# Gathering the per-edge weights during the relation products, and deriving the expert weight slot from the expert number on the tensor engine

A Trainium2 kernel in raw Bass, reviewed for correctness before it was run.

## The reference

~~~python
import numpy as np
import jax
import jax.numpy as jnp
def _softmax(x, axis=-1):
    return jax.nn.softmax(x, axis=axis)
def _gelu(x):
    return jax.nn.gelu(x, approximate=True)
def _silu(x):
    return jax.nn.silu(x)
def _sigmoid(x):
    return jax.nn.sigmoid(x)
def _layernorm(x, axis=-1, eps=1e-05):
    m = jnp.mean(x, axis=axis, keepdims=True)
    v = jnp.var(x, axis=axis, keepdims=True)
    return (x - m) / jnp.sqrt(v + eps)
def _scatter_add(tgt, idx, src, axis=0):
    return tgt.at[idx].add(src)
def _segment_sum(src, seg, n):
    return jax.ops.segment_sum(src, seg, n)
kernel_name = 'mk_gnn_ffn_d1_gnn_r8_355786'
def setup_inputs(seed: int=0):
    np.random.seed(seed)
    _w = jnp.asarray
    def _rec_inputs():
        import jax
        import jax.numpy as jnp
        _gk = jax.random.key(seed)
        x = -6.415e-05 + 1 * jax.random.normal(jax.random.fold_in(_gk, 1), (1250, 1024), jnp.float32)
        _s = jax.random.randint(jax.random.fold_in(_gk, 2), (10000,), 0, 1250, jnp.int32)
        _d = jax.random.randint(jax.random.fold_in(_gk, 3), (10000,), 0, 1250, jnp.int32)
        _loop = jnp.arange(1250, dtype=jnp.int32)
        src = jnp.concatenate([_s, _d, _loop])
        dst = jnp.concatenate([_d, _s, _loop])
        _o = jnp.argsort(dst, stable=True)
        src = src[_o]
        dst = dst[_o]
        edge_type_8 = jax.random.randint(jax.random.fold_in(_gk, 12), (21250,), 0, 8, jnp.int32)
        return (x, src, dst, edge_type_8)
    x, src, dst, edge_type_8 = _rec_inputs()
    def _L0_gnn_setup():
        import jax, jax.numpy as jnp
        import numpy as np
        N, D, R, E = (1250, 1024, 8, 10000)
        def _rgcn(x, edge_index, edge_type, weight, root, bias):
            src, dst = (edge_index[0], edge_index[1])
            msgs = x[src]
            out = x @ root + bias
            n = x.shape[0]
            for r in range(weight.shape[0]):
                mask = (edge_type == r).astype(x.dtype)
                sums = jax.ops.segment_sum(msgs * mask[:, None], dst, num_segments=n)
                cnt = jax.ops.segment_sum(mask, dst, num_segments=n)
                mean = sums / jnp.maximum(cnt, 1.0)[:, None]
                out = out + mean @ weight[r]
            return out
        key = jax.random.key(seed)
        ks = jax.random.split(key, 8)
        s = 1.0 / np.sqrt(D)
        x = jax.random.normal(ks[0], (N, D), dtype=jnp.float32)
        edge_index = jax.random.randint(ks[1], (2, E), 0, N, dtype=jnp.int64)
        edge_type = jax.random.randint(ks[2], (E,), 0, R, dtype=jnp.int64)
        weight = jax.random.normal(ks[3], (R, D, D), dtype=jnp.float32) * s
        root = jax.random.normal(ks[4], (D, D), dtype=jnp.float32) * s
        bias = jnp.zeros((D,), dtype=jnp.float32)
        w_gate = jax.random.normal(ks[5], (2 * D, D), dtype=jnp.float32) * (1.0 / np.sqrt(2 * D))
        b_gate = jnp.zeros((D,), dtype=jnp.float32)
        return {'x': x, 'edge_index': edge_index, 'edge_type': edge_type, 'weight': weight, 'root': root, 'bias': bias, 'w_gate': w_gate, 'b_gate': b_gate}
    _L0_gnn_all = _L0_gnn_setup()
    _L0_gnn_in = {k: v for k, v in _L0_gnn_all.items() if k in ('weight', 'root', 'bias', 'w_gate', 'b_gate')}
    del _L0_gnn_all
    def _L0_ffn_setup():
        import jax, jax.numpy as jnp
        import numpy as np
        E, K, D, H = (8, 2, 1024, 256)
        B, S = (1, 1024)
        def _grouped_swiglu(x_sorted, counts, w1, w2, w3):
            if hasattr(jax.lax, 'ragged_dot'):
                gs = counts.astype(jnp.int32)
                h = jax.nn.silu(jax.lax.ragged_dot(x_sorted, w1, gs)) * jax.lax.ragged_dot(x_sorted, w3, gs)
                return jax.lax.ragged_dot(h, w2, gs)
            pos = jnp.arange(x_sorted.shape[0])
            eid = jnp.searchsorted(jnp.cumsum(counts), pos, side='right')
            out = jnp.zeros((x_sorted.shape[0], w2.shape[-1]), x_sorted.dtype)
            for e in range(w1.shape[0]):
                xm = jnp.where((eid == e)[:, None], x_sorted, 0.0)
                he = jax.nn.silu(xm @ w1[e]) * (xm @ w3[e])
                out = out + he @ w2[e]
            return out
        key = jax.random.key(seed)
        k0, k1, k2, k3, k4 = jax.random.split(key, 5)
        sD = 1.0 / np.sqrt(D)
        sH = 1.0 / np.sqrt(H)
        return {'hidden_states': jax.random.normal(k0, (B, S, D), jnp.float32), 'gate_w': jax.random.normal(k1, (E, D), jnp.float32) * sD, 'w1': jax.random.normal(k2, (E, D, H), jnp.float32) * sD, 'w2': jax.random.normal(k3, (E, H, D), jnp.float32) * sH, 'w3': jax.random.normal(k4, (E, D, H), jnp.float32) * sD}
    _L0_ffn_all = _L0_ffn_setup()
    _L0_ffn_in = {k: v for k, v in _L0_ffn_all.items() if k in ('gate_w', 'w1', 'w2', 'w3')}
    del _L0_ffn_all
    return {'x': x, 'src': src, 'dst': dst, 'edge_type_8': edge_type_8, 'L0_gnn_weight': _L0_gnn_in['weight'], 'L0_gnn_root': _L0_gnn_in['root'], 'L0_gnn_bias': _L0_gnn_in['bias'], 'L0_gnn_w_gate': _L0_gnn_in['w_gate'], 'L0_gnn_b_gate': _L0_gnn_in['b_gate'], 'L0_ffn_gate_w': _L0_ffn_in['gate_w'], 'L0_ffn_w1': _L0_ffn_in['w1'], 'L0_ffn_w2': _L0_ffn_in['w2'], 'L0_ffn_w3': _L0_ffn_in['w3']}
def reference(x, src, dst, edge_type_8, L0_gnn_weight, L0_gnn_root, L0_gnn_bias, L0_gnn_w_gate, L0_gnn_b_gate, L0_ffn_gate_w, L0_ffn_w1, L0_ffn_w2, L0_ffn_w3):
    import jax
    import jax.numpy as jnp
    def _L0_gnn_ref(x, edge_index, edge_type, weight, root, bias, w_gate, b_gate):
        import jax, jax.numpy as jnp
        import numpy as np
        N, D, R, E = (1250, 1024, 8, 10000)
        def _rgcn(x, edge_index, edge_type, weight, root, bias):
            src, dst = (edge_index[0], edge_index[1])
            msgs = x[src]
            out = x @ root + bias
            n = x.shape[0]
            for r in range(weight.shape[0]):
                mask = (edge_type == r).astype(x.dtype)
                sums = jax.ops.segment_sum(msgs * mask[:, None], dst, num_segments=n)
                cnt = jax.ops.segment_sum(mask, dst, num_segments=n)
                mean = sums / jnp.maximum(cnt, 1.0)[:, None]
                out = out + mean @ weight[r]
            return out
        u = _rgcn(x, edge_index, edge_type, weight, root, bias)
        z = jnp.concatenate([u, x], axis=1) @ w_gate + b_gate
        h = jnp.tanh(u) * z + x * (1.0 - z)
        return h
    def _L0_ffn_ref(hidden_states, gate_w, w1, w2, w3):
        import jax, jax.numpy as jnp
        import numpy as np
        E, K, D, H = (8, 2, 1024, 256)
        B, S = (1, 1024)
        def _grouped_swiglu(x_sorted, counts, w1, w2, w3):
            if hasattr(jax.lax, 'ragged_dot'):
                gs = counts.astype(jnp.int32)
                h = jax.nn.silu(jax.lax.ragged_dot(x_sorted, w1, gs)) * jax.lax.ragged_dot(x_sorted, w3, gs)
                return jax.lax.ragged_dot(h, w2, gs)
            pos = jnp.arange(x_sorted.shape[0])
            eid = jnp.searchsorted(jnp.cumsum(counts), pos, side='right')
            out = jnp.zeros((x_sorted.shape[0], w2.shape[-1]), x_sorted.dtype)
            for e in range(w1.shape[0]):
                xm = jnp.where((eid == e)[:, None], x_sorted, 0.0)
                he = jax.nn.silu(xm @ w1[e]) * (xm @ w3[e])
                out = out + he @ w2[e]
            return out
        x = hidden_states.reshape(-1, D)
        N = x.shape[0]
        scores = jax.nn.softmax(x @ gate_w.T, axis=-1)
        top_scores, sel = jax.lax.top_k(scores, K)
        sel_flat = sel.T.reshape(-1)
        scores_flat = top_scores.T.reshape(-1)
        order = jnp.argsort(sel_flat, stable=True)
        tok_sorted = order % N
        scores_sorted = scores_flat[order]
        counts = jnp.bincount(sel_flat, length=E)
        x_sorted = x[tok_sorted]
        y = _grouped_swiglu(x_sorted, counts, w1, w2, w3)
        weighted = y * scores_sorted[:, None]
        out = jnp.zeros((N, D), x.dtype).at[tok_sorted].add(weighted)
        return out.reshape(hidden_states.shape)
    edge_index = jnp.stack([src, dst])
    x = x + _L0_gnn_ref(_layernorm(x, axis=-1), edge_index, edge_type_8, L0_gnn_weight, L0_gnn_root, L0_gnn_bias, L0_gnn_w_gate, L0_gnn_b_gate)
    x = x + _L0_ffn_ref(_layernorm(x, axis=-1)[None], L0_ffn_gate_w, L0_ffn_w1, L0_ffn_w2, L0_ffn_w3)[0]
    return x
_drawn_inputs = setup_inputs
def setup_inputs(seed=0):
    import zlib
    import numpy as np
    out = dict(_drawn_inputs(seed))
    spreads = {'L0_gnn_bias': (0.0, 0.1), 'L0_gnn_b_gate': (0.0, 0.1)}
    factors = {}
    for name, (base, spread) in spreads.items():
        noise = np.random.default_rng([zlib.crc32(name.encode()), seed]).standard_normal(out[name].shape)
        drawn = base * np.exp(spread * noise) if base else spread * noise
        out[name] = jnp.asarray(drawn.astype(out[name].dtype))
    for name, factor in factors.items():
        out[name] = (out[name] * factor).astype(out[name].dtype)
    return out
~~~

## The kernel before

This version passed the check below.

Parts that the change does not touch are left out, as marked.

~~~python
import numpy as np
import concourse.bass as bass
from concourse import mybir
from contextlib import ExitStack
F32 = mybir.dt.float32
F32R = mybir.dt.float32r
BF16 = mybir.dt.bfloat16
I32 = mybir.dt.int32
U32 = mybir.dt.uint32
ALU = mybir.AluOpType
ACT = mybir.ActivationFunctionType
AX = mybir.AxisListType
P = 128
BANK = 512
EPS = 1e-5
GROUP = 2
def shapes(x, src, weight, w1, gate_w):
    s = {}
    s["N"], s["D"] = x.shape
    s["E"] = src.shape[0]
    s["R"] = weight.shape[0]
    s["X"], _, s["H"] = w1.shape
# ... lines 23 to 35 left out
def build_program(nc, x, src, dst, edge_type, weight, root, bias, w_gate, b_gate,
                  gate_w, w1, w2, w3, out):
    s = shapes(x, src, weight, w1, gate_w)
    N, D, R, X, H, NT, NP, KC, HC = (s[k] for k in ("N", "D", "R", "X", "H", "NT", "NP", "KC", "HC"))
    E, EFULL, EREST, ECOLS, ET, MT, MTE = (
        s[k] for k in ("E", "EFULL", "EREST", "ECOLS", "ET", "MT", "MTE"))
    LASTP = N - (NT - 1) * P
    HALF = D // 2
    assert ET % 4 == 0 and ECOLS >= EFULL + (EREST > 0) and HALF == BANK and D == 1024 and R == 8 and X == 8
    KEYS = NP * R
    KHI = KEYS // 256
    with ExitStack() as ctx:
        banks = ctx.enter_context(nc.psum_tensor("banks", [P, 8 * BANK], F32))
        psum = [banks[:, i * BANK:(i + 1) * BANK] for i in range(8)]
        def sem(name):
            return ctx.enter_context(nc.semaphore(name))
# ... lines 52 to 62 left out
        KB = 1024
        base = -(-nc.sbuf_base // 32) * 32
        LIMIT = nc.sbuf_base + nc.sbuf_bytes_remaining
        keep = Zone(base, 13 * KB // 2)
        OFF_T = base + 13 * KB // 2
        OFF_STAGE = OFF_T + 80 * KB
        OFF_YOUT = OFF_STAGE + 8 * KB
        OFF_W0 = OFF_YOUT + 8 * KB
        OFF_W1 = OFF_W0 + 32 * KB
        OFF_END = OFF_W1 + 32 * KB
# ... lines 73 to 85 left out
        def dram(name, shape, dt=F32):
            return nc.dram_tensor(name, shape, dt, kind="Internal").ap()
        Y = dram("Y", (R * NP, D))
        YX = dram("YX", (2, NP, D))
        INV = dram("INV", (KEYS, 1))
# ... lines 91 to 116 left out
        ones_f = z2t.put("ones_f", [P, ECOLS], F32)
        edge_tmp = z2t.put("edge_tmp", [P, ECOLS], I32)
        dlo = z2t.put("dlo", [P, ECOLS], F32)
        blk = z2t.put("blk", [P, ECOLS], F32)
        typ = z2t.put("typ", [P, ECOLS], F32)
        posf = z2t.put("posf", [P, ECOLS], F32)
        src_i = z2t.put("src_i", [P, ECOLS], I32)
        dst_i = z2t.put("dst_i", [P, ECOLS], I32)
        typ_i = z2t.put("typ_i", [P, ECOLS], I32)
        cnt_f = z2t.put("cnt_f", [P, 3, NT], F32)
        cnt_i = z2t.put("cnt_i", [P, 2, NT], I32)
        XA = 6
        x_first = nc.alloc_sbuf_tensor_at("x_first", [P, XA, D], F32, offset=OFF_W1)
# ... lines 130 to 133 left out
        def x_tile(j):
            return x_first[:, j] if j < XA else x_last[:, j - XA]
        LN_GROUPS = ((0, 1), (1, 2), (2, 3), (3, 4), (4, 6), (6, 8), (8, NT))
        xin = [sem(f"x_loaded{j}") for j in range(NT)]
# ... lines 138 to 144 left out
            sem("norm_ready"), sem("transposed"), sem("xhi_written"), sem("xlo_written"))
        var_ready, sqrt_ready = sem("var_ready"), sem("sqrt_ready")
        groups = [list(range(a, min(a + 3, NT))) for a in range(0, NT, 3)]
        stage = nc.alloc_sbuf_tensor_at("w_stage", [P, 2, 2, HALF], F32, offset=OFF_STAGE)
        w_early = nc.alloc_sbuf_tensor_at("w_early", [P, 2, 2, HALF], F32, offset=OFF_YOUT)
        yout = nc.alloc_sbuf_tensor_at("y_out", [P, 4, HALF], F32, offset=OFF_YOUT)
        whi = [nc.alloc_sbuf_tensor_at(f"whi{h}", [P, KC, HALF], F32R, offset=o)
               for h, o in enumerate((OFF_W0, OFF_W1))]
        wlo = [nc.alloc_sbuf_tensor_at(f"wlo{h}", [P, KC, HALF], F32R, offset=o + 16 * KB)
               for h, o in enumerate((OFF_W0, OFF_W1))]
        z2b = Zone(z2.at, LIMIT - z2.at)
        CPQ = 7
        SORT_R = ECOLS // (8 * CPQ)
        assert SORT_R * 8 * CPQ == ECOLS
        oh_lo = z2b.put("oh_lo", [P, CPQ, P], F32R)
        oh_val = z2b.put("oh_val", [P, CPQ, 2, ET], F32R)
        oh_khi = z2b.put("oh_khi", [P, CPQ, KHI], BF16)
        oh_klo = z2b.put("oh_klo", [P, CPQ, 256], BF16)
        placed = z2b.put("placed", [P, 2, ET], F32)
        placed_i = z2b.put("placed_i", [P, 3, ET], I32)
        tfl = z2b.put("tfl", [P, 4, ET], F32)
        inv = z2b.put("inv", [KHI, 256], F32)
        YB, PLACE_BANK, COUNT_BANK = 4, psum[6], psum[7]
        w_in = [sem(f"w_stage_loaded{i}") for i in range(2)]
        early_in = [sem(f"w_early_loaded{i}") for i in range(2)]
        def staged(r, h, q):
            if isinstance(r, int) and (r, h) == (0, 0):
                return (stage[:, q], w_in[q], 16) if q < 2 else (w_early[:, q - 2], early_in[q - 2], 16)
            return stage[:, q % 2], w_in[q % 2], 16 * (r * 4 + h * 2 + q // 2)
        w_hi, w_lo = sem("w_hi_written"), sem("w_lo_written")
        y_ready, y_evac = sem("y_ready"), sem("y_evacuated")
        y_out = [sem(f"y_stored{i}") for i in range(YB)]
        cols_ready, cols_used = sem("onehots_ready"), sem("onehots_used")
        acc_set, inv_ready, inv_out, key_ready = (
            sem("acc_set"), sem("inv_ready"), sem("inv_stored"), sem("keys_ready"))
        RANK_AFTER = ((0, NT - 1), (1, 3))
        FIRST_SPLITS, FIRST_LOADS = (3, 5, 7, 8), (4, 6, 8, 9)
        def w_rows(w, q, h):
            return w[2 * q * P:(2 * q + 2) * P, h * HALF:(h + 1) * HALF].rearrange("(k p) n -> p k n", p=P)
        with nc.Block() as block:
            @block.sync
            def _(sp):
                def load(r, h, q, first=False):
                    n = r * 8 + h * 4 + q
                    if not first:
                        sp.wait_ge(w_lo, n - 1)
                    w = (weight[bass.ds(r, 1)].rearrange("a k n -> (a k) n") if not isinstance(r, int)
                         else root if r == R else weight[r])
                    place, arrived, _ = staged(r, h, q)
                    sp.dma_start(place, w_rows(w, q, h)).then_inc(arrived, 16)
                def store(r, h, j):
                    m = r * 2 * NT + h * NT + j
                    sp.wait_ge(y_evac, m + 1)
                    sp.dma_start(Y[bass.ds(r * NP + j * P, P), h * HALF:(h + 1) * HALF],
                                 yout[:, (h * NT + j) % YB]).then_inc(y_out[(h * NT + j) % YB], 16)
                def load_x(*tiles):
# ... lines 201 to 233 left out
            def _(act):
# ... lines 235 to 241 left out
                def evacuate(r, h, j, first=False):
# ... lines 243 to 245 left out
                    if not (first and h * NT + j < YB):
                        act.wait_ge(y_out[slot], 16 * (r * (2 * NT // YB) + (h * NT + j) // YB))
                    nc.scalar.activation(yout[:, slot], psum[slot][:], ACT.Copy).then_inc(y_evac, 1)
                def root_of(g):
                    a, b = LN_GROUPS[g]
# ... lines 251 to 286 left out
            def _(dve):
# ... lines 288 to 424 left out
                step(v.tensor_scalar(inv[:], COUNT_BANK[0:KHI, 0:256], 1.0, None, ALU.max))
                v.reciprocal(inv[:], inv[:]).then_inc(inv_ready, 1)
                step(v.tensor_copy(placed_i[:, 0], placed[:, 1]))
                step(v.tensor_scalar(placed_i[:, 1], placed_i[:, 0], 3, None, ALU.arith_shift_right))
# ... lines 429 to 431 left out
                step(v.scalar_tensor_tensor(edge_row[:], tfl[:, 0], float(NP), placed[:, 0], ALU.mult, ALU.add))
                step(v.tensor_scalar(tfl[:, 1], iota[:, 0:ET], float(P), None, ALU.mult))
                step(v.memset(tfl[:, 2], 0.0))
                for j in range(1, NT):
# ... lines 436 to 438 left out
                step(v.scalar_tensor_tensor(tfl[:, 3], tfl[:, 2], float(P * R), placed[:, 1], ALU.mult, ALU.add))
                v.tensor_scalar(edge_key[:], tfl[:, 3], -float(R), 0.0, ALU.add, ALU.max).then_inc(key_ready, 1)
                with dve.Fori(1 + SORT_R, R - 1) as r:
                    relation(r, False)
                relation(R - 1, False)
            @block.gpsimd
            def _(pool):
                built = sem("built")
                nc.gpsimd.memset(ident[:], 0.0).then_inc(built, 1)
                nc.gpsimd.memset(tri[:], 1.0).then_inc(built, 1)
                pool.wait_ge(built, 2)
                nc.gpsimd.affine_select(out=ident[:], in_=ident[:], compare_op=ALU.not_equal, fill=1.0,
                                        base=0, pattern=[[-1, P]], channel_multiplier=1).then_inc(consts, 1)
                nc.gpsimd.affine_select(out=tri[:], in_=tri[:], compare_op=ALU.is_gt, fill=0.0,
                                        base=0, pattern=[[1, P]], channel_multiplier=-1).then_inc(consts, 1)
                nc.gpsimd.memset(ones[:], 1.0).then_inc(consts, 1)
                nc.gpsimd.iota(iota[:], pattern=[[1, 257]], base=0, channel_multiplier=0,
                               allow_small_or_imprecise_dtypes=True).then_inc(consts, 1)
                nc.gpsimd.iota(lanes[:], pattern=[[1, 1]], base=0, channel_multiplier=1,
                               allow_small_or_imprecise_dtypes=True).then_inc(consts, 1)
                pool.wait_ge(edges_set, 1)
                for tile, vec in ((src_i, src), (dst_i, dst), (typ_i, edge_type)):
                    pool.dma_start(tile[:, 0:EFULL], vec[0:EFULL * P].rearrange("(p c) -> p c", p=P)
                                   ).then_inc(edges_in, 16)
                    pool.dma_start(tile[0:EREST, EFULL:EFULL + 1],
                                   vec[EFULL * P:E].rearrange("(p c) -> p c", c=1)).then_inc(edges_in, 16)
                pool.wait_ge(inv_ready, 1)
                pool.dma_start(INV.rearrange("(a b) c -> a (b c)", b=256), inv[:]).then_inc(inv_out, 16)
                pool.wait_ge(inv_out, 16)
                pool.wait_ge(key_ready, 1)
                for j in range(NT):
                    pool.dma_start(acc[:, j * D:(j + 1) * D], bias.partition_broadcast(P)).then_inc(acc_set, 16)
                pool.wait_ge(acc_set, 16 * NT)
            @block.tensor
            def _(pe):
                def product(r, h, j, first=False):
                    m = r * 2 * NT + h * NT + j
                    slot = (h * NT + j) % YB
                    if first and h == 0:
                        pe.wait_ge(lo_done, 2 * (j + 1))
                    if not (first and h * NT + j < YB):
                        pe.wait_ge(y_evac, m + 1 - YB)
                    at = slice(j * P, (j + 1) * P)
                    for k in range(KC):
                        if j == 0 and k % 2 == 0:
                            pe.wait_ge(w_lo, r * 8 + h * 4 + k // 2 + 1)
                        pe.matmul(psum[slot][:], xhi[:, k, at], whi[h][:, k], start=(k == 0), stop=False)
                        pe.matmul(psum[slot][:], xhi[:, k, at], wlo[h][:, k], start=False, stop=False)
                        ins = pe.matmul(psum[slot][:], xlo[:, k, at], whi[h][:, k], start=False, stop=(k == KC - 1))
                    ins.then_inc(y_ready, 1)
                def columns(r, part, first=False, last=False):
                    pe.wait_ge(cols_ready, (r - 1) * 8 + part + 1)
                    for i in range(CPQ):
                        a, z = first and i == 0, last and i == CPQ - 1
                        pe.matmul(PLACE_BANK[:, 0:2 * ET], oh_lo[:, i],
                                  oh_val[:, i].rearrange("p a t -> p (a t)"), start=a, stop=z, skip_group_check=True)
                        ins = pe.matmul(COUNT_BANK[0:KHI, 0:256], oh_khi[:, i], oh_klo[:, i],
# ... lines 496 to 539 left out
        GR, HR, SR, SG = 5, 3, 8, 4
# ... lines 541 to 544 left out
        LAG_SPLIT, LAG_OUT = 3, 4
# ... lines 546 to 567 left out
        with nc.Block() as block:
            @block.sync
            def _(sp):
# ... lines 571 to 592 left out
                        load(g + 2, 0)
                        load(g + 2, 1)
                for i in range(2):
                    sp.wait_ge(y_out[i], 16 * 2 * NT)
            @block.gpsimd
            def _(pool):
                for t in range(ET):
                    if t >= GR:
                        pool.wait_ge(g_used, t - GR + 1)
                    nc.gpsimd.indirect_dma_start(
                        out=gath[:, t % GR], out_offset=None, in_=Y,
                        in_offset=bass.IndirectOffsetOnAxis(ap=edge_row[:, t:t + 1], axis=0)).then_inc(g_in[t % GR], 16)
                    nc.gpsimd.indirect_dma_start(
                        out=edge_w[:, t:t + 1], out_offset=None, in_=INV,
                        in_offset=bass.IndirectOffsetOnAxis(ap=edge_key[:, t:t + 1], axis=0)).then_inc(g_in[t % GR], 16)
            @block.scalar
            def _(act):
                def split_hi(g, q):
                    act.wait_ge(w_in[q % 2], 16 * (2 * (g - 1) + q // 2 + 1))
                    if q < 3:
                        act.wait_ge(w_free, 3 * (g - 1) + q + 1)
                    else:
                        act.wait_ge(y_ready, g * NT)
                    nc.scalar.activation(whi[0][:, 2 * q:2 * q + 2, :], stage[:, q % 2], ACT.Copy).then_inc(w_hi, 1)
                def edges_hi(t):
                    act.wait_ge(g_in[t % GR], 32 * (t // GR + 1))
                    if t >= HR:
                        act.wait_ge(g_used, t - HR + 1)
                    nc.scalar.activation(ghi[:, t % HR], gath[:, t % GR], ACT.Copy,
                                         scale=edge_w[:, t:t + 1]).then_inc(g_hi, 1)
                def evacuate(g, j):
                    act.wait_ge(y_ready, g * NT + j + 1)
                    if g * NT + j >= 2:
                        act.wait_ge(y_out[j % 2], 16 * (g * (NT // 2) + j // 2))
                    nc.scalar.activation(yout[:, j % 2], psum[j % 2][:], ACT.Copy).then_inc(y_evac, 1)
                for what, *n in steps():
                    if what == "edges":
                        edges_hi(*n)
# ... lines 631 to 635 left out
            def _(dve):
# ... lines 637 to 649 left out
                def edges_lo(t):
                    dve.wait_ge(g_hi, t + 1)
                    v.scalar_tensor_tensor(glo[:, t % GR], gath[:, t % GR], edge_w[:, t:t + 1],
                                           ghi[:, t % HR].bitcast(F32), ALU.mult, ALU.subtract).then_inc(g_lo, 1)
                def accumulate(n):
                    block_of = dve.value_load(tile_block[0:1, n * GROUP:n * GROUP + 1], min_val=0, max_val=NT - 1)
                    dve.wait_ge(g_used, GROUP * (n + 1))
                    if n:
# ... lines 658 to 730 left out
        LOGITS = psum[6]
# ... lines 732 to 750 left out
        with nc.Block() as block:
# ... lines 752 to 797 left out
            @block.gpsimd
            def _(pool):
                pool.wait_ge(rows_in, 16)
                for j in range(NT):
                    i = j % 2
                    pool.wait_ge(xn_done, j + 1)
                    pool.wait_ge(th_done, j + 1)
                    nc.gpsimd.tensor_tensor(th[:, i], th[:, i], xn[:, i], ALU.subtract).then_inc(diff_done, 1)
                    pool.wait_ge(g_in4[i], 16 * (j // 2 + 1))
                    nc.gpsimd.tensor_tensor(zg[:, i], zg[:, i], bgate_b[:], ALU.add).then_inc(bg_done, 1)
                    nc.gpsimd.tensor_tensor(xr[:, i], xr[:, i], xn[:, i], ALU.add).then_inc(sum_done, 1)
            @block.scalar
            def _(act):
# ... lines 811 to 989 left out
        ce = z5.put("ce", [P, 4, X], F32)
        ce_i = z5.put("ce_i", [P, 2, X], I32)
        ones_e = z5.put("ones_e", [P, C2], F32)
        pos = z5.put("pos", [P, C2], F32)
        pos_i = z5.put("pos_i", [P, 3, C2], I32)
        p_lo = z5.put("p_lo", [P, C2], F32)
        p_hi = z5.put("p_hi", [P, C2], F32)
        tok_f = z5.put("tok_f", [P, NT], F32)
        poh_lo = z5.put("poh_lo", [P, C2, P], F32R)
        tok_s = z5.put("tok_s", [P, MTE], F32)
        tok_i = z5.put("tok_i", [P, MTE], I32)
        tok_c = z5.put("tok_c", [P, NT, 2], F32)
        sc = z5.put("sc", [P, 2, NT, 2], F32R)
        score = z5.put("score", [P, 2, MTE], F32)
        lane_row = z5.put("lane_row", [P, 1], F32)
        add_s = z5.put("add_s", [P, 2, MTE], F32)
        add_i = z5.put("add_i", [P, MTE], I32)
        te = z5.put("te", [P, 2, MTE], F32)
        tile_expert = z5.put("tile_expert", [P, MTE], I32)
        tile_slot = z5.put("tile_slot", [P, MTE], I32)
        first_tile = z5.put("first_tile", [P, X], I32)
        rt_lg, rt_exp, rt_oh, rt_tot, rt_rank, rt_poh, rt_tok, rt_idx, rt_ready = (
            sem("shifted_logits_ready"), sem("exp_done"), sem("expert_onehot_ready"), sem("expert_totals_done"),
            sem("expert_ranks_done"), sem("token_onehots_ready"), sem("tokens_placed"), sem("token_index_ready"),
            sem("tile_expert_ready"))
        rt_iota = sem("token_numbers_ready")
        w13hi = z5.put("w13hi", [P, 2, KC, 2 * H], F32R)
        w13lo = z5.put("w13lo", [P, 2, KC, 2 * H], F32R)
        w2hi = z5.put("w2hi", [P, 2, HC, D], F32R)
        w2lo = z5.put("w2lo", [P, 2, HC, D], F32R)
        raw13 = z5.put("raw13", [P, KC, 2 * H], F32)
        raw2 = z5.put("raw2", [P, HC, D], F32)
        GX = 4
# ... lines 1023 to 1026 left out
        minus = z5.put("minus", [P, P], F32R)
        tile_hot = nc.alloc_sbuf_tensor_at("tile_hot", [P, C2, MTE], F32, offset=z5.at)
        place_val = nc.alloc_sbuf_tensor_at("place_val", [P, C2, 3, MTE], F32R,
                                            offset=z5.at + 4 * C2 * MTE)
        assert 16 * C2 * MTE <= 24 * KB
        h_raw = z5.put("h_raw", [P, 2, 2 * H], F32)
        gate_s = z5.put("gate_s", [P, 2, H], F32)
# ... lines 1034 to 1052 left out
        with nc.Block() as block:
            @block.sync
            def _(sp):
                for e in range(X):
# ... lines 1057 to 1063 left out
                    sp.dma_start(raw2[:], w2[e].rearrange("(k p) n -> p k n", p=P)).then_inc(raw2_in, 16)
                sp.wait_ge(ye_out[0], 16 * ((MT + 1) // 2))
                sp.wait_ge(ye_out[1], 16 * (MT // 2))
                for j in range(0, NT, 2):
                    at = slice(j * P, min(N, (j + 2) * P))
                    sp.dma_start(out[at, :], X1[at, :]).then_inc(out_stored, 16)
                sp.wait_ge(out_stored, 16 * (NT // 2))
            @block.gpsimd
            def _(pool):
                nc.gpsimd.iota(tok_f[:], pattern=[[P, NT]], base=1, channel_multiplier=1,
                               allow_small_or_imprecise_dtypes=True).then_inc(rt_iota, 1)
                pool.wait_ge(rt_idx, 1)
                def gather(i):
                    if i >= GX:
                        pool.wait_ge(xt_done, 2 * (i - GX + 1))
                    nc.gpsimd.indirect_dma_start(
                        out=xg[:, i % GX], out_offset=None, in_=XN2,
                        in_offset=bass.IndirectOffsetOnAxis(ap=tok_i[:, i:i + 1], axis=0)).then_inc(xg_in[i % GX], 16)
                def silu(i):
                    s = i % 2
                    pool.wait_ge(h_read, i + 1)
                    nc.gpsimd.tensor_tensor(prod_s[:, s], h_raw[:, s, 0:H], h_raw[:, s, H:2 * H],
                                            ALU.mult).then_inc(p_done, 1)
                    pool.wait_ge(p_done, i + 1)
                    pool.wait_ge(s_done, i + 1)
                    if i >= 2:
                        pool.wait_ge(gt_done, i - 1)
                    nc.gpsimd.tensor_tensor(act_g[:, s], prod_s[:, s], gate_s[:, s], ALU.mult).then_inc(g_done, 1)
                def add_out(i):
                    for c in range(2):
                        pool.wait_ge(ye_evac[c], i + 1)
                    if i >= 1:
                        pool.wait_ge(ye_out[(i - 1) % 2], 16 * ((i - 1) // 2 + 1))
                    nc.gpsimd.indirect_dma_start(
                        out=X1, out_offset=bass.IndirectOffsetOnAxis(ap=add_i[:, i:i + 1], axis=0),
                        in_=ye[:, i % 2], in_offset=None, compute_op=ALU.add).then_inc(ye_out[i % 2], 16)
                for i in range(GX):
                    gather(i)
                silu(0)
                pool.wait_ge(score_ready, 1)
                for i in range(MT):
                    if i + GX < MT:
# ... lines 1106 to 1176 left out
            def _(dve):
# ... lines 1178 to 1202 left out
                TOT = psum[4][:, 0:X * C2].rearrange("p (e c) -> p e c", e=X)
# ... lines 1204 to 1207 left out
                step(v.tensor_tensor(bef[:], bef[:], TOT, ALU.subtract))
                step(v.tensor_scalar(ce_i[:, 0, :], ce[:, 0, :], float(P - 1), None, ALU.add))
                step(v.tensor_scalar(ce_i[:, 1, :], ce_i[:, 0, :], 7, 7, ALU.arith_shift_right, ALU.logical_shift_left))
                step(v.tensor_copy(ce[:, 1, :], ce_i[:, 1, :]))
                step(v.tensor_tensor_scan(ce[:, 2, :], ones_e[:, 0:X], ce[:, 1, :], 0.0, ALU.mult, ALU.add))
                step(v.tensor_tensor(ce[:, 3, :], ce[:, 2, :], ce[:, 1, :], ALU.subtract))
                step(v.tensor_scalar(te[:, 0, :], iota[:, 0:MTE], float(P), None, ALU.mult))
                step(v.memset(te[:, 1, :], 0.0))
                for e in range(1, X):
                    step(v.scalar_tensor_tensor(te[:, 1, :], te[:, 0, :], ce[:, 3, e:e + 1], te[:, 1, :],
                                                ALU.is_ge, ALU.add))
                step(v.tensor_copy(tile_expert[:], te[:, 1, :]))
                step(v.tensor_scalar(tile_slot[:], tile_expert[:], 1, None, ALU.bitwise_and))
                v.tensor_scalar(first_tile[:], ce[:, 3, :], 1.0 / P, None, ALU.mult).then_inc(rt_ready, 1)
                dve.wait_ge(rt_rank, 1)
                step(v.tensor_tensor(wit[:], bef[:], psum[5][:, 0:X * C2].rearrange("p (e c) -> p e c", e=X), ALU.add))
                step(v.tensor_tensor(wit[:], wit[:], ce[:, 3, :].unsqueeze(2).to_broadcast([P, X, C2]), ALU.add))
                step(v.tensor_tensor(wit[:], wit[:], oh_e[:], ALU.mult))
                step(v.tensor_reduce(pos[:], wit[:].rearrange("p e c -> p c e"), AX.X, ALU.add))
                step(v.tensor_scalar(past[:, 1:2], past[:, 0:1], float(P * 256 // X), None, ALU.mult))
                step(v.tensor_scalar(pos[:, C2 - 2:C2], pos[:, C2 - 2:C2], past[:, 1:2], None, ALU.add))
                step(v.tensor_copy(pos_i[:, 0, :], pos[:]))
                step(v.tensor_scalar(pos_i[:, 1, :], pos_i[:, 0, :], P - 1, None, ALU.bitwise_and))
                step(v.tensor_scalar(pos_i[:, 2, :], pos_i[:, 0, :], 7, None, ALU.arith_shift_right))
                step(v.tensor_copy(p_lo[:], pos_i[:, 1, :]))
# ... lines 1233 to 1236 left out
                v.tensor_tensor(sc[:, 1], top[:, :, 0:2], sc[:, 0].bitcast(F32), ALU.subtract)
                step(v.tensor_tensor(tile_hot[:], iota[:, 0:MTE].unsqueeze(1).to_broadcast([P, C2, MTE]),
                                     p_hi[:].unsqueeze(2).to_broadcast([P, C2, MTE]), ALU.is_equal))
                for n, val in enumerate((tok_c[:], sc[:, 0].bitcast(F32), sc[:, 1].bitcast(F32))):
                    v.tensor_tensor(place_val[:, :, n], tile_hot[:],
                                    flat(val).unsqueeze(2).to_broadcast([P, C2, MTE]), ALU.mult)
                for c in range(C2):
                    v.tensor_scalar(poh_lo[:, c], iota[:, 0:P], p_lo[:, c:c + 1], None,
                                    ALU.is_equal).then_inc(rt_poh, 1)
                dve.wait_ge(rt_tok, 1)
                step(v.tensor_scalar(tok_s[:], psum[7][:, 0:MTE], -1.0, 0.0, ALU.add, ALU.max))
                v.tensor_copy(tok_i[:], tok_s[:]).then_inc(rt_idx, 1)
                step(v.tensor_copy(score[:, 1], psum[7][:, 2 * MTE:3 * MTE]))
                step(v.tensor_scalar(lane_row[:], lanes[:], float(NP + 1), None, ALU.add))
                step(v.tensor_tensor(score[:, 0], psum[7][:, MTE:2 * MTE], score[:, 1], ALU.add))
                step(v.tensor_scalar(add_s[:, 0], psum[7][:, 0:MTE], 0.5, lane_row[:], ALU.is_lt, ALU.mult))
                step(v.scalar_tensor_tensor(add_s[:, 1], psum[7][:, 0:MTE], -1.0, add_s[:, 0], ALU.add, ALU.add))
                v.tensor_copy(add_i[:], add_s[:, 1]).then_inc(score_ready, 1)
                v.tensor_scalar(minus[:], ident[:], -1.0, None, ALU.mult).then_inc(minus_ready, 1)
                for e in range(X):
                    s = e % 2
                    tiles_before = None
                    if e >= 2:
                        tiles_before = dve.value_load(first_tile[0:1, e - 1:e], min_val=0, max_val=MT)
                        dve.wait_ge(hidden_done, tiles_before + 1)
                    dve.wait_ge(raw13_in, 32 * (e + 1))
# ... lines 1263 to 1275 left out
            def _(pe):
                pe.wait_ge(rt_oh, 1)
                pe.matmul(psum[4][:, 0:X * C2], ones[:], oh_e[:].rearrange("p e c -> p (e c)"),
                          start=True, stop=True).then_inc(rt_tot, 1)
                pe.matmul(psum[5][:, 0:X * C2], tri[:], oh_e[:].rearrange("p e c -> p (e c)"),
                          start=True, stop=True).then_inc(rt_rank, 1)
                for c in range(C2):
                    pe.wait_ge(rt_poh, c + 1)
                    ins = pe.matmul(psum[7][:, 0:3 * MTE], poh_lo[:, c], place_val[:, c].rearrange("p a t -> p (a t)"),
                                    start=(c == 0), stop=(c == C2 - 1))
                ins.then_inc(rt_tok, 1)
                def expert_of(i):
                    return pe.value_load(tile_expert[0:1, i:i + 1], min_val=0, max_val=X - 1)
                def slot_of(i):
                    return pe.value_load(tile_slot[0:1, i:i + 1], min_val=0, max_val=1)
                def turn_x(i):
                    pe.wait_ge(xg_in[i % GX], 16 * (i // GX + 1))
                    for g in range(2):
                        if i >= 1:
                            pe.wait_ge(xt_lo, 2 * (i - 1) + g + 1)
                        for k in range(4):
                            c = 4 * g + k
                            ins = pe.matmul(psum[2 + g][:, k * P:(k + 1) * P], xg[:, i % GX, c * P:(c + 1) * P],
                                            ident[:], is_transpose=True, start=(k == 0), stop=False,
                                            skip_group_check=True)
                        ins.then_inc(xt_done, 1)
                def less_hi_x(i):
                    s = i % 2
                    for g in range(2):
                        pe.wait_ge(xt_hi, 2 * i + g + 1)
                        pe.matmul(psum[2 + g][:], minus[:], xthi[:, s, g * BANK:(g + 1) * BANK], start=False,
                                  stop=True, skip_group_check=True).then_inc(xt_left, 1)
                def less_hi_g(i):
                    pe.wait_ge(gt_hi, i + 1)
                    pe.matmul(psum[4][:, 0:H], minus[:], gthi[:, i % 2], start=False, stop=True,
                              skip_group_check=True).then_inc(gt_left, 1)
                def hidden(i, c, expert, slot):
                    s = i % 2
                    pe.wait_ge(w13_ready[c], expert + 1)
                    if c == 0:
                        pe.wait_ge(xt_lo, 2 * (i + 1))
                        if i >= 2:
                            pe.wait_ge(h_tanh, i - 1)
                            pe.wait_ge(h_read, i - 1)
                    for k in range(4 * c, 4 * c + 4):
                        at = slice(k * P, (k + 1) * P)
                        w_hi = w13hi[:, bass.ds(slot, 1), k].rearrange("p a n -> p (a n)")
                        w_lo = w13lo[:, bass.ds(slot, 1), k].rearrange("p a n -> p (a n)")
                        pe.matmul(psum[s][:], xthi[:, s, at], w_hi, start=(k == 0), stop=False)
                        pe.matmul(psum[s][:], xthi[:, s, at], w_lo, start=False, stop=False)
                        ins = pe.matmul(psum[s][:], xtlo[:, s, at], w_hi, start=False, stop=(k == KC - 1))
                    if c == 1:
                        ins.then_inc(hidden_done, 1)
                def turn_g(i):
                    s = i % 2
                    pe.wait_ge(g_done, i + 1)
                    if i >= 1:
                        pe.wait_ge(gt_lo, i)
                    for k in range(HC):
                        ins = pe.matmul(psum[4][:, k * P:(k + 1) * P], act_g[:, s, k * P:(k + 1) * P], ident[:],
                                        is_transpose=True, start=(k == 0), stop=False, skip_group_check=True)
                    ins.then_inc(gt_done, 1)
                def outputs(i, expert, slot):
                    s = i % 2
                    pe.wait_ge(w2_ready, expert + 1)
                    pe.wait_ge(gt_lo, i + 1)
                    for c in range(2):
                        if i >= 1:
                            pe.wait_ge(ye_evac[c], i)
                        cols = slice(c * BANK, (c + 1) * BANK)
                        for k in range(HC):
                            at = slice(k * P, (k + 1) * P)
                            w_hi = w2hi[:, bass.ds(slot, 1), k, cols].rearrange("p a n -> p (a n)")
                            w_lo = w2lo[:, bass.ds(slot, 1), k, cols].rearrange("p a n -> p (a n)")
                            pe.matmul(psum[5 + c][:], gthi[:, s, at], w_hi, start=(k == 0), stop=False)
                            pe.matmul(psum[5 + c][:], gthi[:, s, at], w_lo, start=False, stop=False)
                            ins = pe.matmul(psum[5 + c][:], gtlo[:, s, at], w_hi, start=False, stop=(k == HC - 1))
                        ins.then_inc(ye_done if c == 0 else out_done, 1)
                pe.sem_inc(hidden_done, 1)
                pe.sem_inc(out_done, 1)
                turn_x(0)
                pe.wait_ge(minus_ready, 1)
                less_hi_x(0)
                turn_x(1)
                pe.wait_ge(rt_ready, 1)
                expert, slot = expert_of(0), slot_of(0)
                hidden(0, 0, expert, slot)
                less_hi_x(1)
                hidden(0, 1, expert, slot)
                for i in range(MT):
                    if i + 2 < MT:
                        turn_x(i + 2)
                    turn_g(i)
                    if i + 1 < MT:
                        next_expert, next_slot = expert_of(i + 1), slot_of(i + 1)
                        hidden(i + 1, 0, next_expert, next_slot)
                    if i + 2 < MT:
                        less_hi_x(i + 2)
                    less_hi_g(i)
                    if i + 1 < MT:
                        hidden(i + 1, 1, next_expert, next_slot)
                    outputs(i, expert, slot)
                    if i + 1 < MT:
                        expert, slot = next_expert, next_slot
_INS = ["x", "src", "dst", "edge_type_8", "L0_gnn_weight", "L0_gnn_root", "L0_gnn_bias", "L0_gnn_w_gate",
        "L0_gnn_b_gate", "L0_ffn_gate_w", "L0_ffn_w1", "L0_ffn_w2", "L0_ffn_w3"]
def kernel(**inputs):
    import numpy as _np
    import concourse.bacc as _bacc
    from concourse import mybir as _mybir
    from concourse.bass_utils import run_bass_kernel_spmd as _run
    nc = _bacc.Bacc("TRN2", target_bir_lowering=False, num_devices=1)
    arrays, args = {}, []
    for name in _INS:
        a = _np.ascontiguousarray(inputs[name])
        arrays[f"in_{name}"] = a
        args.append(nc.dram_tensor(f"in_{name}", a.shape, _mybir.dt.from_np(a.dtype), kind="ExternalInput").ap())
    result = nc.dram_tensor("result", inputs["x"].shape, _mybir.dt.float32, kind="ExternalOutput").ap()
    build_program(nc, *args, result)
    r = _run(nc, [arrays], core_ids=[0])
    return r.results[0]["result"]
~~~

## The change

The gathers of each edge's reciprocal count from `INV` move out of the edge phase into the first block. There they run on the GpSimd queue beside the relation products, with at most `W_FLIGHT` of them outstanding, so the edge phase only gathers message rows. In the expert phase the table `tile_slot` and its loads go away: the slot becomes `expert & 1`. The expert number is also loaded one tile ahead, before the output matmuls of the tile in front.

~~~diff
--- before.py
+++ after.py
@@ -153,8 +153,9 @@
         wlo = [nc.alloc_sbuf_tensor_at(f"wlo{h}", [P, KC, HALF], F32R, offset=o + 16 * KB)
                for h, o in enumerate((OFF_W0, OFF_W1))]
         z2b = Zone(z2.at, LIMIT - z2.at)
         CPQ = 7
+        W_FLIGHT = 2
         SORT_R = ECOLS // (8 * CPQ)
         assert SORT_R * 8 * CPQ == ECOLS
         oh_lo = z2b.put("oh_lo", [P, CPQ, P], F32R)
         oh_val = z2b.put("oh_val", [P, CPQ, 2, ET], F32R)
@@ -174,10 +175,10 @@
         w_hi, w_lo = sem("w_hi_written"), sem("w_lo_written")
         y_ready, y_evac = sem("y_ready"), sem("y_evacuated")
         y_out = [sem(f"y_stored{i}") for i in range(YB)]
         cols_ready, cols_used = sem("onehots_ready"), sem("onehots_used")
-        acc_set, inv_ready, inv_out, key_ready = (
-            sem("acc_set"), sem("inv_ready"), sem("inv_stored"), sem("keys_ready"))
+        acc_set, inv_ready, inv_out, key_ready, w_gathered = (
+            sem("acc_set"), sem("inv_ready"), sem("inv_stored"), sem("keys_ready"), sem("edge_w_gathered"))
         RANK_AFTER = ((0, NT - 1), (1, 3))
         FIRST_SPLITS, FIRST_LOADS = (3, 5, 7, 8), (4, 6, 8, 9)
         def w_rows(w, q, h):
             return w[2 * q * P:(2 * q + 2) * P, h * HALF:(h + 1) * HALF].rearrange("(k p) n -> p k n", p=P)
@@ -465,10 +466,17 @@
                 pool.wait_ge(inv_ready, 1)
                 pool.dma_start(INV.rearrange("(a b) c -> a (b c)", b=256), inv[:]).then_inc(inv_out, 16)
                 pool.wait_ge(inv_out, 16)
                 pool.wait_ge(key_ready, 1)
+                for t in range(ET):
+                    if t >= W_FLIGHT:
+                        pool.wait_ge(w_gathered, 16 * (t - W_FLIGHT + 1))
+                    nc.gpsimd.indirect_dma_start(
+                        out=edge_w[:, t:t + 1], out_offset=None, in_=INV,
+                        in_offset=bass.IndirectOffsetOnAxis(ap=edge_key[:, t:t + 1], axis=0)).then_inc(w_gathered, 16)
                 for j in range(NT):
                     pool.dma_start(acc[:, j * D:(j + 1) * D], bias.partition_broadcast(P)).then_inc(acc_set, 16)
+                pool.wait_ge(w_gathered, 16 * ET)
                 pool.wait_ge(acc_set, 16 * NT)
             @block.tensor
             def _(pe):
                 def product(r, h, j, first=False):
@@ -601,11 +609,8 @@
                         pool.wait_ge(g_used, t - GR + 1)
                     nc.gpsimd.indirect_dma_start(
                         out=gath[:, t % GR], out_offset=None, in_=Y,
                         in_offset=bass.IndirectOffsetOnAxis(ap=edge_row[:, t:t + 1], axis=0)).then_inc(g_in[t % GR], 16)
-                    nc.gpsimd.indirect_dma_start(
-                        out=edge_w[:, t:t + 1], out_offset=None, in_=INV,
-                        in_offset=bass.IndirectOffsetOnAxis(ap=edge_key[:, t:t + 1], axis=0)).then_inc(g_in[t % GR], 16)
             @block.scalar
             def _(act):
                 def split_hi(g, q):
                     act.wait_ge(w_in[q % 2], 16 * (2 * (g - 1) + q // 2 + 1))
@@ -614,9 +619,9 @@
                     else:
                         act.wait_ge(y_ready, g * NT)
                     nc.scalar.activation(whi[0][:, 2 * q:2 * q + 2, :], stage[:, q % 2], ACT.Copy).then_inc(w_hi, 1)
                 def edges_hi(t):
-                    act.wait_ge(g_in[t % GR], 32 * (t // GR + 1))
+                    act.wait_ge(g_in[t % GR], 16 * (t // GR + 1))
                     if t >= HR:
                         act.wait_ge(g_used, t - HR + 1)
                     nc.scalar.activation(ghi[:, t % HR], gath[:, t % GR], ACT.Copy,
                                          scale=edge_w[:, t:t + 1]).then_inc(g_hi, 1)
@@ -1005,9 +1010,8 @@
         add_s = z5.put("add_s", [P, 2, MTE], F32)
         add_i = z5.put("add_i", [P, MTE], I32)
         te = z5.put("te", [P, 2, MTE], F32)
         tile_expert = z5.put("tile_expert", [P, MTE], I32)
-        tile_slot = z5.put("tile_slot", [P, MTE], I32)
         first_tile = z5.put("first_tile", [P, X], I32)
         rt_lg, rt_exp, rt_oh, rt_tot, rt_rank, rt_poh, rt_tok, rt_idx, rt_ready = (
             sem("shifted_logits_ready"), sem("exp_done"), sem("expert_onehot_ready"), sem("expert_totals_done"),
             sem("expert_ranks_done"), sem("token_onehots_ready"), sem("tokens_placed"), sem("token_index_ready"),
@@ -1216,9 +1220,8 @@
                 for e in range(1, X):
                     step(v.scalar_tensor_tensor(te[:, 1, :], te[:, 0, :], ce[:, 3, e:e + 1], te[:, 1, :],
                                                 ALU.is_ge, ALU.add))
                 step(v.tensor_copy(tile_expert[:], te[:, 1, :]))
-                step(v.tensor_scalar(tile_slot[:], tile_expert[:], 1, None, ALU.bitwise_and))
                 v.tensor_scalar(first_tile[:], ce[:, 3, :], 1.0 / P, None, ALU.mult).then_inc(rt_ready, 1)
                 dve.wait_ge(rt_rank, 1)
                 step(v.tensor_tensor(wit[:], bef[:], psum[5][:, 0:X * C2].rearrange("p (e c) -> p e c", e=X), ALU.add))
                 step(v.tensor_tensor(wit[:], wit[:], ce[:, 3, :].unsqueeze(2).to_broadcast([P, X, C2]), ALU.add))
@@ -1285,10 +1288,8 @@
                                     start=(c == 0), stop=(c == C2 - 1))
                 ins.then_inc(rt_tok, 1)
                 def expert_of(i):
                     return pe.value_load(tile_expert[0:1, i:i + 1], min_val=0, max_val=X - 1)
-                def slot_of(i):
-                    return pe.value_load(tile_slot[0:1, i:i + 1], min_val=0, max_val=1)
                 def turn_x(i):
                     pe.wait_ge(xg_in[i % GX], 16 * (i // GX + 1))
                     for g in range(2):
                         if i >= 1:
@@ -1308,10 +1309,10 @@
                 def less_hi_g(i):
                     pe.wait_ge(gt_hi, i + 1)
                     pe.matmul(psum[4][:, 0:H], minus[:], gthi[:, i % 2], start=False, stop=True,
                               skip_group_check=True).then_inc(gt_left, 1)
-                def hidden(i, c, expert, slot):
-                    s = i % 2
+                def hidden(i, c, expert):
+                    s, slot = i % 2, expert & 1
                     pe.wait_ge(w13_ready[c], expert + 1)
                     if c == 0:
                         pe.wait_ge(xt_lo, 2 * (i + 1))
                         if i >= 2:
@@ -1334,10 +1335,10 @@
                     for k in range(HC):
                         ins = pe.matmul(psum[4][:, k * P:(k + 1) * P], act_g[:, s, k * P:(k + 1) * P], ident[:],
                                         is_transpose=True, start=(k == 0), stop=False, skip_group_check=True)
                     ins.then_inc(gt_done, 1)
-                def outputs(i, expert, slot):
-                    s = i % 2
+                def outputs(i, expert):
+                    s, slot = i % 2, expert & 1
                     pe.wait_ge(w2_ready, expert + 1)
                     pe.wait_ge(gt_lo, i + 1)
                     for c in range(2):
                         if i >= 1:
@@ -1357,27 +1358,31 @@
                 pe.wait_ge(minus_ready, 1)
                 less_hi_x(0)
                 turn_x(1)
                 pe.wait_ge(rt_ready, 1)
-                expert, slot = expert_of(0), slot_of(0)
-                hidden(0, 0, expert, slot)
+                expert = expert_of(0)
+                hidden(0, 0, expert)
                 less_hi_x(1)
-                hidden(0, 1, expert, slot)
+                hidden(0, 1, expert)
+                next_expert = expert_of(1)
                 for i in range(MT):
                     if i + 2 < MT:
                         turn_x(i + 2)
                     turn_g(i)
                     if i + 1 < MT:
-                        next_expert, next_slot = expert_of(i + 1), slot_of(i + 1)
-                        hidden(i + 1, 0, next_expert, next_slot)
+                        hidden(i + 1, 0, next_expert)
                     if i + 2 < MT:
                         less_hi_x(i + 2)
                     less_hi_g(i)
                     if i + 1 < MT:
-                        hidden(i + 1, 1, next_expert, next_slot)
-                    outputs(i, expert, slot)
+                        hidden(i + 1, 1, next_expert)
+                    if i + 2 < MT:
+                        expert_after = expert_of(i + 2)
+                    outputs(i, expert)
                     if i + 1 < MT:
-                        expert, slot = next_expert, next_slot
+                        expert = next_expert
+                    if i + 2 < MT:
+                        next_expert = expert_after
 _INS = ["x", "src", "dst", "edge_type_8", "L0_gnn_weight", "L0_gnn_root", "L0_gnn_bias", "L0_gnn_w_gate",
         "L0_gnn_b_gate", "L0_ffn_gate_w", "L0_ffn_w1", "L0_ffn_w2", "L0_ffn_w3"]
 def kernel(**inputs):
     import numpy as _np
~~~

## The check

The check is the build for the chip, then a run in the instruction-level simulator with its race detector on. The run must end, and the outputs must be finite and agree with the reference within bounds. The ways it can end:

A. it passes
B. a data race: two accesses to the same memory (SBUF, PSUM or DRAM) that nothing orders, a PSUM bank conflict among them
C. a semaphore race: a wait that different increments can meet, or an increment or clear that is not ordered with a wait and can change what the wait sees
D. deadlock or hang: instructions wait on each other for ever, whether the build finds the cycle, the simulator stops, or the run times out
E. NaN or inf turns up in an output or on the way
F. wrong values: finite, but they differ from the reference by more than the check allows
G. a read of memory that was never written or still holds another tile's data, or an access out of bounds
H. the build refuses the kernel: no space, an operand or instruction that the hardware rules do not allow, or a check of the builder such as low-precision accumulation
I. the chip stops the program with an error

## The review, before the run

**Gather inputs in the first block.** `INV` is stored from `inv` and followed by `pool.wait_ge(inv_out, 16)`, so the DRAM table has landed before any gather reads it. The last writer of `edge_key` is the `tensor_scalar` that carries `.then_inc(key_ready, 1)`, and Pool waits for it. Both inputs are ordered. The key clamp and index range are unchanged.

**Gather outputs.** Each gather writes its own column `edge_w[:, t:t+1]`, so no two overlap. ScalarE and VectorE read them only in the next block. Pool ends this block with `pool.wait_ge(w_gathered, 16 * ET)`, the total of all increments, so that final wait is sound. `edge_w` must be allocated before the first block and must not share bytes with live buffers. Its allocation is not shown; beside `edge_row` and `edge_key` it would be safe.

**The throttle on `w_gathered`.** This deserves the least trust. All `ET` gathers increment one semaphore by 16, and from t = 2 Pool executes `pool.wait_ge(w_gathered, 16 * (t - W_FLIGHT + 1))`.

- t = 0 and t = 1 are issued with no wait between them, so 32 increments are outstanding.
- At t = 2 the wait is for 16. Gather 0 can supply all 16, gather 1 can, or each can supply a share.
- At t = 3 the wait is for 32, with gathers 0, 1 and 2 issued, 48 increments in all. Since the previous wait did not establish that gather 0 finished, several combinations meet it.
- The pattern continues to the last trip. Before each wait, 16·t increments have been issued and only 16·(t−1) are demanded.

The Trainium skill's "DMA: Bandwidth & Descriptors" says that a DMA's engines finish independently, that one queue does not order completions, and that each in-flight slot needs its own semaphore. Sharing the Pool queue therefore does not identify the increments that met a wait.

No data depends on the intermediate waits, because the columns are disjoint and the final wait is complete. Wrong values are therefore unlikely. A detector that examines waits can still object to a threshold that different increments reach.

The rest of the kernel avoids this form. `g_in[t % GR]`, `xg_in[i % GX]`, `y_out[...]`, `w_in[q % 2]` and `xin[j]` are per slot or per tile. `acc_set` and `out_stored` are waited on for their totals. A pair `w_gathered[t % 2]`, waited on at `16 * (t // 2)`, would have one gather in flight per semaphore. `W_FLIGHT = 1` would also be unambiguous.

**`g_in` counts.** One gather per tile remains, and `edges_hi` now waits for `16 * (t // GR + 1)`. Reuse of a slot is held by `g_used`. Safe.

**Deadlock.** Every throttled wait asks for less than has been issued. No engine waits on Pool inside that loop, and the bias loads follow it. Safe.

**Expert slot.** `tile_slot` was `tile_expert` bitwise-and 1, so `expert & 1` gives the same number. The risk is in the builder: it must accept `&` on a loaded value, and the result as the start in `bass.ds(slot, 1)` on a dimension of size 2. Register expressions such as `expert + 1` were already accepted.

**Expert prefetch.** `next_expert = expert_of(1)` precedes the loop. Trip i loads tile i+2 only when `i + 2 < MT`, and the rotation gives `outputs(i, expert)` tile i's number. `rt_ready` is signalled after the stepped write of `tile_expert`. Safe.

**Layout and numerics.** Removing `tile_slot` only moves later tiles of its zone downwards. Arithmetic and dtypes are unchanged, so no new source of NaN appears.

Chances: A 17%, B 4%, C 63%, D 2%, E 1%, F 2%, G 1%, H 9%, I 1%.

Forecast: C

## The result

The version failed with a semaphore race.

~~~text
SemaphoreRace: Pool (I-3002) waits for semaphore $144 edge_w_gathered >= 16, which can be met by Pool (I-2996) (incremented it to 16) and also by Pool (I-2999) (incremented it to 32): on hardware the wait may pass after either.
~~~

## The repair

A later version passed the same check. Against the failing version:

~~~diff
--- before.py
+++ after.py
@@ -148,19 +148,18 @@
         stage = nc.alloc_sbuf_tensor_at("w_stage", [P, 2, 2, HALF], F32, offset=OFF_STAGE)
         w_early = nc.alloc_sbuf_tensor_at("w_early", [P, 2, 2, HALF], F32, offset=OFF_YOUT)
         yout = nc.alloc_sbuf_tensor_at("y_out", [P, 4, HALF], F32, offset=OFF_YOUT)
         whi = [nc.alloc_sbuf_tensor_at(f"whi{h}", [P, KC, HALF], F32R, offset=o)
                for h, o in enumerate((OFF_W0, OFF_W1))]
         wlo = [nc.alloc_sbuf_tensor_at(f"wlo{h}", [P, KC, HALF], F32R, offset=o + 16 * KB)
                for h, o in enumerate((OFF_W0, OFF_W1))]
         z2b = Zone(z2.at, LIMIT - z2.at)
         CPQ = 7
-        W_FLIGHT = 2
         SORT_R = ECOLS // (8 * CPQ)
         assert SORT_R * 8 * CPQ == ECOLS
         oh_lo = z2b.put("oh_lo", [P, CPQ, P], F32R)
         oh_val = z2b.put("oh_val", [P, CPQ, 2, ET], F32R)
         oh_khi = z2b.put("oh_khi", [P, CPQ, KHI], BF16)
         oh_klo = z2b.put("oh_klo", [P, CPQ, 256], BF16)
         placed = z2b.put("placed", [P, 2, ET], F32)
         placed_i = z2b.put("placed_i", [P, 3, ET], I32)
         tfl = z2b.put("tfl", [P, 4, ET], F32)
@@ -171,19 +170,20 @@
         def staged(r, h, q):
             if isinstance(r, int) and (r, h) == (0, 0):
                 return (stage[:, q], w_in[q], 16) if q < 2 else (w_early[:, q - 2], early_in[q - 2], 16)
             return stage[:, q % 2], w_in[q % 2], 16 * (r * 4 + h * 2 + q // 2)
         w_hi, w_lo = sem("w_hi_written"), sem("w_lo_written")
         y_ready, y_evac = sem("y_ready"), sem("y_evacuated")
         y_out = [sem(f"y_stored{i}") for i in range(YB)]
         cols_ready, cols_used = sem("onehots_ready"), sem("onehots_used")
         acc_set, inv_ready, inv_out, key_ready, w_gathered = (
-            sem("acc_set"), sem("inv_ready"), sem("inv_stored"), sem("keys_ready"), sem("edge_w_gathered"))
+            sem("acc_set"), sem("inv_ready"), sem("inv_stored"), sem("keys_ready"),
+            [sem(f"edge_w_gathered{i}") for i in range(2)])
         RANK_AFTER = ((0, NT - 1), (1, 3))
         FIRST_SPLITS, FIRST_LOADS = (3, 5, 7, 8), (4, 6, 8, 9)
         def w_rows(w, q, h):
             return w[2 * q * P:(2 * q + 2) * P, h * HALF:(h + 1) * HALF].rearrange("(k p) n -> p k n", p=P)
         with nc.Block() as block:
             @block.sync
             def _(sp):
                 def load(r, h, q, first=False):
                     n = r * 8 + h * 4 + q
@@ -462,26 +462,27 @@
                     pool.dma_start(tile[:, 0:EFULL], vec[0:EFULL * P].rearrange("(p c) -> p c", p=P)
                                    ).then_inc(edges_in, 16)
                     pool.dma_start(tile[0:EREST, EFULL:EFULL + 1],
                                    vec[EFULL * P:E].rearrange("(p c) -> p c", c=1)).then_inc(edges_in, 16)
                 pool.wait_ge(inv_ready, 1)
                 pool.dma_start(INV.rearrange("(a b) c -> a (b c)", b=256), inv[:]).then_inc(inv_out, 16)
                 pool.wait_ge(inv_out, 16)
                 pool.wait_ge(key_ready, 1)
                 for t in range(ET):
-                    if t >= W_FLIGHT:
-                        pool.wait_ge(w_gathered, 16 * (t - W_FLIGHT + 1))
+                    if t >= 2:
+                        pool.wait_ge(w_gathered[t % 2], 16 * (t // 2))
                     nc.gpsimd.indirect_dma_start(
                         out=edge_w[:, t:t + 1], out_offset=None, in_=INV,
-                        in_offset=bass.IndirectOffsetOnAxis(ap=edge_key[:, t:t + 1], axis=0)).then_inc(w_gathered, 16)
+                        in_offset=bass.IndirectOffsetOnAxis(ap=edge_key[:, t:t + 1], axis=0)).then_inc(w_gathered[t % 2], 16)
                 for j in range(NT):
                     pool.dma_start(acc[:, j * D:(j + 1) * D], bias.partition_broadcast(P)).then_inc(acc_set, 16)
-                pool.wait_ge(w_gathered, 16 * ET)
+                for i in range(2):
+                    pool.wait_ge(w_gathered[i], 16 * ET // 2)
                 pool.wait_ge(acc_set, 16 * NT)
             @block.tensor
             def _(pe):
                 def product(r, h, j, first=False):
                     m = r * 2 * NT + h * NT + j
                     slot = (h * NT + j) % YB
                     if first and h == 0:
                         pe.wait_ge(lo_done, 2 * (j + 1))
                     if not (first and h * NT + j < YB):
~~~

## Which parts matter

Each of these was run through the same check:

- the repair without its part at lines 157 to 157 (from `W_FLIGHT = 2`) of the failing version: passed the check

## Why

The fault is the throttle on the new weight gathers in the first block's GpSimd code. Every trip ends with `.then_inc(w_gathered, 16)` on the same semaphore. From t = 2 each trip begins with `pool.wait_ge(w_gathered, 16 * (t - W_FLIGHT + 1))`, and `W_FLIGHT` is 2.

Trips 0 and 1 do not wait, so two gathers can be in flight when trip 2 begins. Its wait asks for 16·(2 − 2 + 1) = 16. By then 32 increments are on their way, 16 from each gather. If gather 0 finishes first, the wait passes because of gather 0. If gather 1 finishes first, the same wait passes while gather 0 is still running. No line orders the two completions.

This is the tool's message. Only these gathers increment `edge_w_gathered`, and a wait for 16 occurs only at t = 2. So I-3002 is the wait of trip 2, and the two instructions that bring the semaphore to 16 and 32, whose numbers come before it, are the gathers of trips 0 and 1. By the same count the fault recurs at each later trip: 16·t increments have been issued and 16·(t − 1) are demanded.

In the repair `w_gathered` becomes a list of two semaphores. Trip t increments `w_gathered[t % 2]` and waits with `pool.wait_ge(w_gathered[t % 2], 16 * (t // 2))`. At t = 2 this asks semaphore 0 for 16, and only gather 0 has been issued against it. At t = 4 it asks for 32, which is all that gathers 0 and 2 can give. Each wait demands the full total issued so far on its semaphore, so a pass proves that gather t − 2 and every earlier one of the same parity are complete.

The last wait had to follow. It becomes one wait per semaphore for `16 * ET // 2`. The assert `ET % 4 == 0` makes ET even, so each semaphore receives exactly ET/2 gathers.

This is a cure and not only a way to quiet the tool: two gathers may still be in flight, and each wait now names the one that must be finished. Deleting `W_FLIGHT = 2` does no work. The repair without that deletion passed.

The repair leaves the expert part of the change as it was: `expert & 1`, the removed `tile_slot` and the earlier load of the next expert. The repaired version passed with all three, so none of them contributes to a failure of this check.

The evidence does not settle whether a throttle of two is needed at all. No run shows the gathers issued without intermediate waits. `W_FLIGHT = 1` on one semaphore would also make each wait ask for the full total, at the cost of one gather at a time (not run).

## On a chip

Probably no wrong results. The gathers write separate columns of `edge_w`, and the block ends with a wait for all `16 * ET` increments before the readers in the next block, as the printed code shows. The intermediate waits could really pass early on a chip, because the Trainium skill's "DMA: Bandwidth & Descriptors" says that two DMAs sharing a semaphore can meet a threshold with mixed increments. The bound of two gathers in flight would then not hold. Whether exceeding it does harm is not shown: the Trainium skill's "Debugging Trainium Hangs" lists too many descriptors on the Pool queue as a cause of hangs, but no count is given for these gathers.

## The review in hindsight

The review was right, in letter and in place. The deciding step was to compare what had been issued with what was demanded: "Before each wait, 16·t increments have been issued and only 16·(t−1) are demanded." It worked trip 2 out first ("Gather 0 can supply all 16, gather 1 can"), which is the pair of increments that the tool reported.

It also kept two questions apart. It found no data at risk, because the columns are disjoint and the final wait is complete, and still did not conclude that the wait was acceptable. That kept it from answering A or B. Its suggested pair `w_gathered[t % 2]` with the threshold `16 * (t // 2)` is the form the repair took.

Its largest remaining doubt was whether the builder accepts `expert & 1` as a slot. The repaired version keeps that expression and passed, so the doubt did not come true. There is no real flaw in the argument.

## What to carry to other kernels

When a change lets several DMAs be in flight on one semaphore, compare at each wait the increments that can have been issued before it passes, by any engine, with the number demanded. If the wait demands less than that total, a later DMA may help to meet it, and issuing from one queue does not order the completions. Give each in-flight slot its own semaphore and wait for its full total there. A wait that guards no data and only limits the number in flight is judged by the same rule.
